# Transformer decoder with attention, a ternary feed-forward and routed experts

A Trainium2 kernel in Tile, and a series of changes to it. Each change is traced through the code, then its result is given.

The kernel keeps four batches of 512 tokens in the SBUF tiles `X` and runs self-attention, cross-attention, a ternary feed-forward, a second self-attention and a mixture of 16 experts over them. TensorE multiplies into PSUM tiles, ScalarE and VectorE evacuate and combine them, GpSimd scatters and gathers rows by index, and the other DMAs printed here start from the SP and ACT queues. In `experts`, the rows of each token's two experts are scattered into `xs`, in blocks of 128 rows per expert. A loop over the blocks computes each one and stores it in `ys`, and a final loop gathers the rows back, scales them and adds them to the shared expert's sum in `acc`. Dependencies tracked on tiles order writers and readers, while Python generators such as `shared` decide when a part's instructions are issued.

## The inputs

The reference program's inputs, by name, type and shape:

~~~text
x: float32 [4, 512, 512]
ctx_512: float32 [4, 512, 128]
L0_attn_Wq: float32 [512, 512]
L0_attn_bq: float32 [512]
L0_attn_Wk: float32 [512, 512]
L0_attn_bk: float32 [512]
L0_attn_Wv: float32 [512, 512]
L0_attn_bv: float32 [512]
L0_attn_Wo: float32 [512, 512]
L0_attn_bo: float32 [512]
L0_ffn_w_gate: float32 [2048, 512]
L0_ffn_w_up: float32 [2048, 512]
L0_ffn_w_down: float32 [512, 2048]
L1_attn_Wq: float32 [512, 512]
L1_attn_bq: float32 [512]
L1_attn_Wk: float32 [512, 512]
L1_attn_bk: float32 [512]
L1_attn_Wv: float32 [512, 512]
L1_attn_bv: float32 [512]
L1_attn_Wo: float32 [512, 512]
L1_attn_bo: float32 [512]
L1_xattn_Wq: float32 [128, 128]
L1_xattn_Wk: float32 [128, 128]
L1_xattn_gamma_raw: float32 []
L1_ffn_router_w: float32 [16, 512]
L1_ffn_router_bias: float32 [16]
L1_ffn_Wu: float32 [16, 512, 256]
L1_ffn_Wg: float32 [16, 512, 256]
L1_ffn_Wd: float32 [16, 256, 512]
L1_ffn_Su: float32 [1, 512, 512]
L1_ffn_Sg: float32 [1, 512, 512]
L1_ffn_Sd: float32 [1, 512, 512]
~~~

## The kernel

This version passes the check below. Parts that the changes do not touch are left out, as marked.

~~~python
import math
from contextlib import ExitStack, contextmanager, nullcontext
from itertools import chain, count
import numpy as np
import concourse.bass as bass
import concourse.tile as tile
from concourse import mybir
from concourse.bass import ts
from concourse.masks import make_causal_mask, make_identity
from concourse._compat import with_exitstack
F32 = mybir.dt.float32
BF16 = mybir.dt.bfloat16
U32 = mybir.dt.uint32
AF = mybir.ActivationFunctionType
ALU = mybir.AluOpType
AX = mybir.AxisListType
PSUM = bass.MemoryType.PSUM
P = 128
B, S, D = 4, 512, 512
NT = S // P
NK = D // P
NE = 16
NF = 2048
TOPK = max(1, int(S * 0.3))
NEG = -1e30
LOWEST = -3.4028235e38
LN_EPS = 1e-5
Q_EPS = 1e-5
MAGIC = 12582912.0
ORDER = mybir.DependencyInfo(mybir.DependencyClass.NoSync, mybir.DependencyReason.DATA)
SYNC = mybir.DependencyInfo(mybir.DependencyClass.Sync, mybir.DependencyReason.DATA)
@with_exitstack
def decoder_kernel(ctx: ExitStack, tc: tile.TileContext, a: dict, out: bass.AP):
    nc = tc.nc
    V, A, G, T = nc.vector, nc.scalar, nc.gpsimd, nc.tensor
    const = ctx.enter_context(tc.tile_pool(name="const", bufs=1))
    small = ctx.enter_context(tc.tile_pool(name="small", bufs=4))
    ps = {}
    @contextmanager
    def psum(pairs, tps, mms):
        with tc.tile_pool(name="ps_sc", bufs=pairs, space=PSUM) as sc, tc.tile_pool(
            name="ps_tp", bufs=tps, space=PSUM
        ) as tp, tc.tile_pool(name="ps_mm", bufs=mms, space=PSUM) as mm:
            ps.update(sc=sc, tp=tp, mm=mm)
            yield
    def psum_pair():
        return ps["sc"].tile([P, 2, 512], F32, tag="sc", name="sc")
    def psum_tp(dt=F32, n=4):
        return ps["tp"].tile([P, n, P], dt, tag="tp", name="tp")
    def psum_mm():
        return ps["mm"].tile([P, 512], F32, tag="mm", name="mm")
    ident = const.tile([P, P], F32, tag="ident", name="ident")
    make_identity(nc, ident)
    ident16 = const.tile([P, P], BF16, tag="ident16", name="ident16")
    make_identity(nc, ident16)
    mask16 = const.tile([P, P], BF16, tag="mask16", name="mask16")
    make_causal_mask(nc, mask16, NEG)
    eps_t = const.tile([P, 1], F32, tag="eps", name="eps_t")
    G.memset(eps_t, LN_EPS)
    ones = const.tile([P, P], F32, tag="ones", name="ones")
    G.memset(ones, 1.0)
    had = const.tile([P, P], F32, tag="had", name="had")
    nc.sync.dma_start(had, a["hadamard"])
    iota_i = const.tile([P, NE], mybir.dt.int32, tag="iotai", name="iota_i")
    G.iota(iota_i, pattern=[[1, NE]], base=0, channel_multiplier=0)
    iota = const.tile([P, NE], F32, tag="iota", name="iota")
    V.tensor_copy(iota, iota_i)
    thr = const.tile([P, B * NT], F32, tag="thr", name="thr")
    ctx_parts = [tc.dram_tile([P, B * S], BF16, name=f"ctx_part{k}") for k in range(3)]
    keys = [tc.dram_tile([P, 8, B * S], BF16, name=f"keys{k}") for k in range(2)]
    X = []
    for b in range(B):
        xb = const.tile([P, NT, D], F32, tag=f"x{b}", name=f"x{b}")
        X.append(xb)
    def load_x(b):
        nc.sync.dma_start(
            X[b], a["x"][ts(b, S), :].rearrange("(t p) d -> p t d", p=P)
        )
    def layernorm(b, x=None):
        x = X[b] if x is None else x
        st = small.tile([P, NT, 6], F32, tag="bst", name="bst")
        mv = small.tile([P, NT, 2], F32, tag="bmv", name="bmv")
        for i in range(NT):
            V.bn_stats(st[:, i, :], x[:, i, :])
            V.bn_aggr(mv[:, i, :], st[:, i, :])
        sd = small.tile([P, NT], F32, tag="bsd", name="bsd")
        A.activation(sd, mv[:, :, 1], AF.Sqrt, bias=eps_t)
        rs = small.tile([P, NT], F32, tag="brs", name="brs")
        V.reciprocal(rs, sd)
        for i in range(NT):
            V.tensor_scalar(
                x[:, i, :], x[:, i, :], mv[:, i, 0:1], rs[:, i : i + 1],
                ALU.subtract, ALU.mult,
            )
# ... lines 95 to 105 left out
    def self_attention(pre, first, background=lambda: None):
        HD, NG, NJ = 32, 4, 4
        scale = 1.0 / math.sqrt(HD)
        multiply, transpose = in_order()
        with tc.tile_pool(name=pre + "w", bufs=1) as wp, tc.tile_pool(
            name=pre + "qkv", bufs=2
        ) as qp, tc.tile_pool(name=pre + "o", bufs=2) as po:
            w = {}
            bias = {}
            for k in "qkvo":
                if k in "qk":
                    bias[k] = wp.tile([P, NK], F32, tag="b" + k, name=pre + "b" + k)
                    nc.scalar.dma_start(bias[k], a[f"{pre}_attn_b{k}"])
                else:
                    bias[k] = wp.tile([P, D], F32, tag="b" + k, name=pre + "b" + k)
# ... lines 121 to 123 left out
                w[k] = wp.tile([P, NK, D], F32, tag="w" + k, name=pre + "w" + k)
# ... lines 125 to 127 left out
            pick = wp.tile([P, P], BF16, tag="pick", name="pick")
# ... lines 129 to 131 left out
            PM = []
            late_keys = wp.tile([P, S], F32, tag="late", name="late_keys")
            G.memset(late_keys, 0.0)
            make_causal_mask(nc, late_keys[:, S - P :], NEG)
            VA = []
            for k in range(2):
                t = wp.tile([P, NT, NJ, 32], BF16, tag=f"pm{k}", name=f"pm{k}")
                G.memset(t, 0.0)
                PM.append(t)
                t = wp.tile([P, NT, 4 * NG, HD], F32, tag=f"va{k}", name=f"va{k}")
                VA.append(t)
            XT, Q, K, ST, NM, O, F = {}, {}, {}, {}, {}, {}, {}
            def load(b):
                XT[b] = qp.tile([P, NK, S], F32, tag="xt", name="xt")
                if first:
                    nc.sync.dma_start(
                        XT[b], a["xT"][:, ts(b, S)].rearrange("(c p) t -> p c t", p=P)
                    )
                    load_x(b)
            def turned(b, i):
                if not first:
                    tp = psum_tp()
                    for c in range(NK):
                        transpose(tp[:, c, :], X[b][:, i, ts(c, P)], ident)
                    A.copy(XT[b][:, :, ts(i, P)], tp)
                G.tensor_tensor(X[b][:, i, :], X[b][:, i, :], bias["o"], ALU.add)
            def project(b, f, k):
                xt = XT[b]
                if k == "q" and f == 0:
                    Q[b] = qp.tile([P, NK, S], F32, tag="qT", name="qT")
                    K[b] = qp.tile([P, NK, S], F32, tag="kT", name="kT")
# ... lines 163 to 187 left out
            def maxima(n, i):
                b, g = divmod(n, NG)
                if n not in ST:
                    ST[n] = po.tile([P, NT, NJ], F32, tag="st", name="st")
# ... lines 192 to 201 left out
                for r in range(NJ):
                    e = po.tile([P, m * P], BF16, tag="e", name="e")
# ... lines 204 to 207 left out
            def parts(n):
                st, pm = ST[n], PM[n % 2]
                rest = po.tile([P, NT, NJ], F32, tag="rest", name="rest")
                V.tensor_scalar(pm[:, :, :, 0], st, -1.0, None, ALU.mult)
                V.scalar_tensor_tensor(
                    rest, st, -1.0, pm[:, :, :, 0], ALU.mult, ALU.subtract
                )
                V.tensor_copy(pm[:, :, :, 1], rest)
                V.tensor_tensor(pm[:, :, :, 2], rest, pm[:, :, :, 1], ALU.subtract)
            def least(n):
                tp = psum_tp(BF16)
                for i in range(NT):
                    transpose(
                        tp[:, i, :], PM[n % 2][:, i].rearrange("p j e -> p (j e)"), ident16
                    )
                NM[n] = po.tile([P, S], BF16, tag="nmT", name="nmT")
                A.copy(NM[n], tp.rearrange("p i t -> p (i t)"))
            PR = {}
            def softmax(n, kb):
# ... lines 227 to 229 left out
                p = PR[n, kb] = po.tile(
# ... lines 231 to 247 left out
            def values(n):
                b, g = divmod(n, NG)
                o, t = psum_mm(), psum_tp().rearrange("p n t -> p (n t)")
                for to, left in ((t, None), (o, VA[b % 2])):
# ... lines 252 to 258 left out
                    u = po.tile([P, S], F32, tag="us" if left is None else "u", name="u", bufs=1)
# ... lines 260 to 263 left out
                if g == 0:
                    O[b] = po.tile([P, NG, S], F32, tag="oT", name="oT", bufs=1)
                F[n] = sums, u
            def finish(n):
                b, g = divmod(n, NG)
                sums, u = F.pop(n)
                for i in range(NT):
                    V.reciprocal(sums[:, ts(i, P)], sums[:, ts(i, P)])
                V.tensor_tensor(O[b][:, g, :], u, sums, ALU.mult)
            def output(b):
                x = X[b]
                st = small.tile([P, NT, 6], F32, tag="bst", name="bst")
                mv = small.tile([P, NT, 2], F32, tag="bmv", name="bmv")
# ... lines 277 to 288 left out
                sd = small.tile([P, NT], F32, tag="bsd", name="bsd")
                A.activation(sd, mv[:, :, 1], AF.Sqrt, bias=eps_t)
                rs = small.tile([P, NT], F32, tag="brs", name="brs")
# ... lines 292 to 304 left out
            def begin(n):
                for _, (f, k) in zip(range(n), begun):
                    for _ in project(0, f, k):
                        yield
                    yield
# ... lines 310 to 349 left out
    def in_order():
        last = []
        def pinned(op):
            def call(*args, **kw):
                ins = op(*args, **kw)
                if last:
                    tc.add_manual_dep(ins.ins, last[0].name, ORDER, reason="in_order")
                last[:] = [ins.ins]
            return call
        return pinned(T.matmul), pinned(T.transpose)
    XD, XG, XP = 16, 8, 8
    KPART = (0, 1, 2, 0, 1, 2, 0, 1)
    def split_context(pool):
        for b in range(B):
            ct = pool.tile([P, S], F32, tag="ct", name="ct")
            nc.sync.dma_start(ct, a["ctxT"][:, ts(b, S)])
            G.tensor_scalar(ct, ct, 0.25, None, ALU.mult)
            for k in range(3):
                c = pool.tile([P, S], BF16, tag=f"ct{k}", name=f"ct{k}")
# ... lines 369 to 377 left out
        one = pool.tile([P, S], BF16, tag="ct0", name="ct0")
# ... lines 379 to 389 left out
    def cross_attention(background):
        HD, NG, NJ, NP = XD, XG, 4, XP
        multiply, transpose = in_order()
        with tc.tile_pool(name="ck", bufs=1) as kp, tc.tile_pool(
            name="cx", bufs=2
        ) as xp, tc.tile_pool(name="cpt", bufs=3) as pt, tc.tile_pool(
            name="co", bufs=2
        ) as po:
            zero = kp.tile([P, D], F32, tag="zero", name="zero")
            G.memset(zero, 0.0)
            KS, KL, VA, XL = [], [], [], []
            for k in range(2):
                KS.append(kp.tile([P, NG, S], BF16, tag=f"ks{k}", name=f"ks{k}"))
                KL.append(kp.tile([P, NG, S], BF16, tag=f"kl{k}", name=f"kl{k}"))
                t = kp.tile([P, NT, NG, 32], F32, tag=f"va{k}", name=f"va{k}")
                V.memset(t, 1.0)
                VA.append(t)
            for k in range(3):
                t = kp.tile([P, NT, NJ, 32], BF16, tag=f"xl{k}", name=f"xl{k}")
                V.memset(t, 0.0)
                XL.append(t)
            def load(b):
                nc.sync.dma_start(KS[b % 2], keys[0][:, :, ts(b, S)])
                nc.sync.dma_start(KL[b % 2], keys[1][:, :, ts(b, S)])
                cv = xp.tile([P, NT, P], F32, tag="cv", name="cv")
# ... lines 415 to 420 left out
            def mine(n):
                b, g = divmod(n, NG)
                return X[b][:, :, g * NJ * HD : (g + 1) * NJ * HD].rearrange(
                    "p i (j e) -> p i j e", e=HD
                )
            XS, QS, QL, NM = {}, {}, {}, {}
            def split(n):
# ... lines 428 to 430 left out
                xs = XS[n] = xp.tile([P, NT, NJ, NP, HD], BF16, tag="xs", name="xs")
                QS[n] = xp.tile([P, NJ, NT, P], BF16, tag="qs", name="qs", bufs=4)
                rest = xp.tile([P, NT, NJ, HD], F32, tag="rest", name="rest")
# ... lines 434 to 441 left out
            def turn(n, h):
                tp = psum_tp(BF16, 8)
                for k in range(8):
                    j, i = divmod(k, NT)
                    transpose(
                        tp[:, k, :], XS[n][:, i, 2 * h + j].rearrange("p k e -> p (k e)"), ident16
                    )
                A.copy(QS[n][:, 2 * h : 2 * h + 2], tp.rearrange("p (j i) t -> p j i t", i=NT))
            def maxima(n, i, h):
                b, g = divmod(n, NG)
                if i == h == 0:
                    NM[n] = po.tile([P, NT, NJ], F32, tag="nm", name="nm")
# ... lines 454 to 468 left out
            def least(n):
                tp = psum_tp(BF16)
                for i in range(NT):
                    transpose(
                        tp[:, i, :], XL[n % 3][:, i].rearrange("p j e -> p (j e)"), ident16
                    )
                ql = QL[n] = xp.tile([P, NT * P], BF16, tag="ql", name="ql")
                A.copy(ql, tp.rearrange("p i t -> p (i t)"))
            def softmax(n, kb):
                b, g = divmod(n, NG)
                p = pt.tile([P, NJ, S], F32, tag="p", name="p")
# ... lines 480 to 494 left out
            def values(n, kb, o, p):
                b, g = divmod(n, NG)
                for j in range(NJ):
                    multiply(
                        o[32 * j : 32 * (j + 1), :], VA[b % 2][:, kb, g, :], p[:, j, :],
                        start=(kb == 0), stop=(kb == NT - 1),
                    )
            def finish(n, o):
                b, g = divmod(n, NG)
                oT = po.tile([P, S], F32, tag="oT", name="oT")
# ... lines 505 to 510 left out
                ri = small.tile([P, NT, NJ], F32, tag="ri", name="ri")
                V.reciprocal(ri, tv[:, :, :, HD])
                oc = po.tile([P, NT, NJ, HD], F32, tag="oc", name="oc")
# ... lines 514 to 556 left out
    def ternary(pool, stage, name, rows, cols):
        src = a[name].rearrange("(c p) o -> p c o", p=P)
        nc_, step = rows // P, 1024
        q = pool.tile([P, nc_, cols], BF16, tag=name, name=name + "_q")
# ... lines 561 to 565 left out
        def load(p):
            shape = src[:, p[0], p[1]].shape
            w = stage.tile(list(shape), F32, tag="w", name="w")
            nc.sync.dma_start(w, src[:, p[0], p[1]])
            return w
        def steps():
            part = small.tile([P, len(pieces)], F32, tag="wpart", name="wpart")
# ... lines 573 to 577 left out
            tot = small.tile([P, 1], F32, tag="wtot", name="wtot")
            V.tensor_reduce(tot, part, AX.X, ALU.add)
            yield
            ps = psum_tp().rearrange("p n t -> p (n t)")
            T.matmul(ps[:, :1], ones, tot, start=True, stop=True)
            V.tensor_scalar(mean, ps[:, :1], 1.0 / (rows * cols), Q_EPS, ALU.mult, ALU.max)
            inv = small.tile([P, 1], F32, tag="winv", name="winv")
            V.reciprocal(inv, mean)
            for p in pieces:
# ... lines 587 to 589 left out
                A.activation(q[:, p[0], p[1]], w, AF.Copy, bias=-MAGIC)
                yield
        mean = pool.tile([P, 1], F32, tag=name + "m", name=name + "_m")
        return q, mean, steps()
    def ffn0(gate, up, down):
        NC, H = NF // P, NF // 2
        c2 = float(np.float32(1.0 / np.sqrt(NF)))
        with tc.tile_pool(name="fx", bufs=2) as xp, tc.tile_pool(
            name="fh", bufs=3
        ) as hp, tc.tile_pool(name="fy", bufs=3) as yp:
            (wg, mg, _), (wu, mu, _), (wd, md, _) = gate, up, down
            pe, dve, act, pool = ({} for _ in range(4))
            def then(order, ins):
                if order:
                    tc.add_manual_dep(ins.ins, order[0].name, ORDER, reason="in_order")
                order[0] = ins.ins
            def v(op, *args):
                then(dve, getattr(V, op)(*args))
            def multiply(*args, **kw):
                then(pe, T.matmul(*args, **kw))
            def transpose(*args):
                then(pe, T.transpose(*args))
            def act_copy(*args):
                then(act, A.copy(*args))
            def act_fn(*args, **kw):
                then(act, A.activation(*args, **kw))
            def g(op, *args):
                then(pool, getattr(G, op)(*args))
            def part(t):
                return X[t // NT][:, t % NT, :]
            state = [{} for _ in range(B * NT)]
            def scales(m, r, c):
                v("tensor_scalar", m, m, c, Q_EPS, ALU.mult, ALU.max)
                v("reciprocal", r, m)
                v("tensor_scalar", r, r, 128.0, c, ALU.mult, ALU.mult)
            def largest(t):
                d = state[t]
                m = small.tile([P, 1], F32, tag="qm", name="qm")
                v("tensor_reduce", m, part(t), AX.X, ALU.max, True)
                d["r"] = small.tile([P, 1], F32, tag="qr", name="qr")
                scales(m, d["r"], 1.0)
                for k, w in (("sg", mg), ("su", mu)):
                    d[k] = small.tile([P, 1], F32, tag=k, name=k)
                    g("tensor_scalar", d[k], m, w, 1.0 / 128.0, ALU.mult, ALU.mult)
            def integers(t):
                d = state[t]
                tq = xp.tile([P, D], F32, tag="t", name="t")
                d["xq"] = xp.tile([P, D], BF16, tag="xq", name="xq")
                v("tensor_scalar", tq, part(t), d["r"], MAGIC, ALU.mult, ALU.add)
                v("tensor_scalar", d["xq"], tq, MAGIC, 127.0, ALU.subtract, ALU.min)
            def turned(t):
                d = state[t]
                tp = psum_tp(BF16)
                for c in range(NK):
                    transpose(tp[:, c, :], d["xq"][:, ts(c, P)], ident16)
                d["xqT"] = xp.tile([P, NK, P], BF16, tag="xqT", name="xqT")
                act_copy(d["xqT"], tp)
            def first(t, f):
                d = state[t]
                d[f] = pp = psum_pair()
                for j, w in enumerate((wg, wu)):
                    for c in range(NK):
                        multiply(
                            pp[:, j, :], d["xqT"][:, c, :], w[:, c, ts(f, 512)],
                            start=(c == 0), stop=(c == NK - 1),
                        )
                d["g"] = hp.tile([P, 512], F32, tag="g", name="g")
                act_fn(d["g"], pp[:, 0, :], AF.Silu, scale=d["sg"])
            def gated(t, f):
                d = state[t]
                d["h", f] = hp.tile([P, 512], F32, tag="h", name="h")
                v(
                    "scalar_tensor_tensor", d["h", f], d[f][:, 1, :], d["su"], d["g"],
                    ALU.mult, ALU.mult,
                )
            def by_feature(t, f):
                d = state[t]
                tp = psum_tp()
                for c in range(4):
                    transpose(tp[:, c, :], d["h", f][:, ts(c, P)], ident)
                d["hT", f] = hp.tile([P, 4, P], F32, tag="hT", name="hT")
                act_copy(d["hT", f], tp)
            def within(t, f):
                d = state[t]
                if f == 0:
                    d["y"] = yp.tile([P, NF], F32, tag="y", name="y")
                    d["z"] = yp.tile([P, NF], F32, tag="z", name="z")
                ph = psum_mm()
                for c in range(4):
                    multiply(ph[:, ts(c, P)], d["hT", f][:, c, :], had, start=True, stop=True)
                act_copy(d["y"][:, ts(f, 512)], ph)
            def level(t, n, half, on):
                d = state[t]
                src, dst = (d["y"], d["z"]) if n % 2 == 0 else (d["z"], d["y"])
                src, dst = (
                    x[:, ts(half, H)].rearrange("p (a s k) -> p a s k", s=2, k=P << n)
                    for x in (src, dst)
                )
                for k, op in enumerate((ALU.add, ALU.subtract)):
                    on("tensor_tensor", dst[:, :, k, :], src[:, :, 0, :], src[:, :, 1, :], op)
            def halves(t):
                y, z = state[t]["y"], state[t]["z"]
                v("tensor_tensor", y[:, :H], z[:, :H], z[:, H:], ALU.add)
                g("tensor_tensor", y[:, H:], z[:, :H], z[:, H:], ALU.subtract)
            def largest2(t):
                d = state[t]
                m = small.tile([P, 1], F32, tag="qm2", name="qm2")
                v("tensor_reduce", m, d["y"], AX.X, ALU.max, True)
                d["r2"] = small.tile([P, 1], F32, tag="qr2", name="qr2")
                scales(m, d["r2"], c2)
                d["sd"] = small.tile([P, 1], F32, tag="sd", name="sd")
                g("tensor_scalar", d["sd"], m, md, 1.0 / 128.0, ALU.mult, ALU.mult)
                act_fn(d["y"], d["y"], AF.Copy, bias=MAGIC, scale=d["r2"])
            def integers2(t):
                d = state[t]
                d["yq"] = hp.tile([P, NF], BF16, tag="yq", name="yq", bufs=2)
                v("tensor_scalar", d["yq"], d["y"], MAGIC, 127.0, ALU.subtract, ALU.min)
            def turned2(t):
                d = state[t]
                d["yqT"] = hp.tile([P, NC, P], BF16, tag="yqT", name="yqT", bufs=2)
                for half in range(2):
                    tp = psum_tp(BF16, 8)
                    for c in range(8):
                        transpose(tp[:, c, :], d["yq"][:, ts(8 * half + c, P)], ident16)
                    act_copy(d["yqT"][:, ts(half, 8), :], tp)
            def last(t):
                d = state[t]
                d["pd"] = psum_mm()
                for c in range(NC):
                    multiply(
                        d["pd"], d["yqT"][:, c, :], wd[:, c, :], start=(c == 0), stop=(c == NC - 1)
                    )
            def residual(t):
                d, x, (b, i) = state[t], part(t), divmod(t, NT)
                v("scalar_tensor_tensor", x, d["pd"], d["sd"], x, ALU.mult, ALU.add)
                if i == 0:
                    d["mv"] = small.tile([P, NT, 2], F32, tag="bmv", name="bmv")
                else:
                    d["mv"] = state[t - 1]["mv"]
                st = small.tile([P, 6], F32, tag="bst1", name="bst1")
                v("bn_stats", st, x)
                v("bn_aggr", d["mv"][:, i, :], st)
                if i == NT - 1:
                    sd = small.tile([P, NT], F32, tag="bsd", name="bsd")
                    act_fn(sd, d["mv"][:, :, 1], AF.Sqrt, bias=eps_t)
                    d["rs"] = sd
            def normalized(t):
                d = state[t]
                rs = small.tile([P, NT], F32, tag="brs", name="brs")
# ... lines 739 to 746 left out
            def at(q, behind, work, *args):
                t, f = divmod(q - behind, 4)
                if f == 0 and 0 <= t < total:
                    work(t, *args)
# ... lines 751 to 753 left out
            for q in range(4 * total + 17):
                if q < 4 * total:
                    first(*divmod(q, 4))
                if 1 <= q <= 4 * total:
                    by_feature(*divmod(q - 1, 4))
                if 2 <= q <= 4 * total + 1:
                    within(*divmod(q - 2, 4))
                at(q, -1, turned)
                at(q, 12, turned2)
# ... lines 763 to 773 left out
                at(q, 15, residual)
                t, f = divmod(q - 16, 4)
                if f == 0 and t >= 0 and t % NT == NT - 1:
                    normalized(t)
                if q < 4 * total:
                    gated(*divmod(q, 4))
    class Similarities:
        def __init__(self, pool):
            self.pool, self.b = pool, None
            self.w = []
            for k in "qk":
                w = pool.tile([P, P], F32, tag="sw" + k, name="sw" + k)
                nc.sync.dma_start(w, a[f"L1_xattn_W{k}"])
                self.w.append(w)
        def tile(self, b, i, tag="sim"):
            if self.b != b:
                self.b = b
                cT = self.pool.tile([P, S], F32, tag="scT", name="scT")
                nc.sync.dma_start(cT, a["ctxT"][:, ts(b, S)])
                self.qk = []
                for k in range(2):
                    ps = psum_tp().rearrange("p n t -> p (n t)")
                    T.matmul(ps, self.w[k], cT, start=True, stop=True)
                    t = self.pool.tile([P, S], F32, tag=f"sqk{k}", name=f"sqk{k}")
                    V.tensor_copy(t, ps)
                    self.qk.append(t)
            ps = psum_tp().rearrange("p n t -> p (n t)")
            T.matmul(ps, self.qk[0][:, ts(i, P)], self.qk[1], start=True, stop=True)
            s = self.pool.tile([P, S], F32, tag=tag, name=tag)
            A.activation(s, ps, AF.Copy, scale=float(np.float32(1.0 / (math.sqrt(32.0) * 4))))
            return s
    STEPS = 10
    proved = const.tile([P, B * NT], F32, tag="proved", name="proved")
    def select(sims, b, tiles):
# ... lines 808 to 810 left out
        s = [sims.tile(b, i, f"sim{i}") for i in tiles]
        def tile_(tag, *shape, bufs=1):
            return pool.tile([P, *shape], F32, tag=tag + key, name=tag + key, bufs=bufs)
        yield
        hi, lo = tile_("hi", n), tile_("lo", n)
        for k in range(n):
# ... lines 817 to 823 left out
        def signs(to, bias):
            for k in range(n):
                e = pool.tile([P, S], BF16, tag="junk", name="junk", bufs=2)
                A.activation(
                    e, s[k], AF.Sign, bias=bias[:, k : k + 1], accum_out=to[:, k : k + 1]
                )
        yield
        for step in range(STEPS):
            signs(c, mid)
# ... lines 833 to 836 left out
            G.tensor_tensor(mid, mid, d, ALU.add)
            yield
        G.tensor_scalar(w, w, 1.01, None, ALU.mult)
        G.tensor_tensor(mid, mid, w, ALU.subtract)
        signs(c, mid)
        m8 = tile_("m8", n, 8)
        for k in range(n):
            y = pool.tile([P, S], F32, tag="y", name="y")
            A.activation(y, s[k], AF.Relu, bias=mid[:, k : k + 1])
            V.scalar_tensor_tensor(y, y, -1e30, s[k], ALU.mult, ALU.add)
            V.max(m8[:, k, :], y)
        yield
        G.tensor_scalar(c, c, -0.5, TOPK - 1 - S / 2.0, ALU.mult, ALU.add)
        oh = tile_("oh", n, 8)
# ... lines 851 to 858 left out
        G.tensor_scalar(neg, thr[:, at], -1.0, None, ALU.mult)
        yield
        signs(c, neg)
        G.tensor_scalar(c, c, S - 2.0 * TOPK + 1, None, ALU.add)
# ... lines 863 to 866 left out
        G.tensor_tensor(proved[:, at], c, neg, ALU.mult)
        yield
    def select_again(sims):
        every = small.tile([P, 1], F32, tag="every", name="every")
        V.tensor_reduce(every, proved, AX.X, ALU.min)
        ps_ = psum_mm()
        T.matmul(ps_[:, :1], ones, every, start=True, stop=True)
        many = small.tile([1, 1], mybir.dt.int32, tag="many", name="many")
        V.tensor_copy(many, ps_[:1, :1])
        with tc.If(nc.values_load(many[:1, :1], min_val=0, max_val=P) < P):
            for b in range(B):
                for i in range(NT):
                    s = sims.tile(b, i)
                    for n in range((TOPK - 1) // 8 + 1):
                        m8 = small.tile([P, 8], F32, tag="m8", name="m8")
                        V.max(m8, s)
                        if n < (TOPK - 1) // 8:
                            V.match_replace(s, m8, s, LOWEST)
                    k = (TOPK - 1) % 8
                    V.tensor_copy(thr[:, b * NT + i : b * NT + i + 1], m8[:, k : k + 1])
    def mix_adjacency(b, sims, ap, half, rest):
        adj = ap.tile([P, NT, S], F32, tag="adj", name="adj")
        for i in range(NT):
            s = sims.tile(b, i)
            sg = ap.tile([P, S], F32, tag="sg", name="sg")
# ... lines 892 to 896 left out
        for i in range(NT):
            tp = psum_tp()
            for c in range(NT):
                T.transpose(tp[:, c, :], adj[:, c, ts(i, P)], ident)
            u = ap.tile([P, S], F32, tag="u", name="u")
            V.tensor_tensor(u, tp.rearrange("p c t -> p (c t)"), adj[:, i, :], ALU.add)
            V.tensor_scalar(u, u, half, None, ALU.mult)
            x = X[b][:, i, :]
            V.scalar_tensor_tensor(x, x, rest, u, ALU.mult, ALU.add)
        layernorm(b)
    F = 256
    TT = B * NT
    NB = (2 * B * S + NE * (P - 1)) // P
    NS = 3
    LS = -(-NB // NS)
    NBP = NS * LS
    def experts(xs, ys):
        with tc.tile_pool(name="mx", bufs=1) as xp:
            acc = [
                xp.tile([P, NT, D], F32, tag=f"acc{b}", name=f"acc{b}") for b in range(2)
            ] + X[2:]
            rw = xp.tile([P, NK, NE], F32, tag="rw", name="rw")
            nc.sync.dma_start(rw, a["router_w"].rearrange("(c p) e -> p c e", p=P))
            rb = xp.tile([P, NE], F32, tag="rb", name="rb")
            nc.sync.dma_start(rb, a["router_bias"].partition_broadcast(P))
            swu = xp.tile([P, NK, 2 * F], F32, tag="swu", name="swu")
            nc.sync.dma_start(swu, a["Su"].rearrange("(c p) f -> p c f", p=P))
            swg = xp.tile([P, NK, 2 * F], F32, tag="swg", name="swg")
            nc.sync.dma_start(swg, a["Sg"].rearrange("(c p) f -> p c f", p=P))
            swd = xp.tile([P, 2 * F // P, D], F32, tag="swd", name="swd")
            nc.sync.dma_start(swd, a["Sd"].rearrange("(c p) o -> p c o", p=P))
            ones16 = xp.tile([P, P], BF16, tag="ones16", name="ones16")
            G.memset(ones16, 1.0)
            lower = xp.tile([P, P], BF16, tag="lower", name="lower")
# ... lines 931 to 934 left out
            jidx_i = xp.tile([1, NBP], mybir.dt.int32, tag="jidxi", name="jidx_i")
            G.iota(jidx_i, pattern=[[1, NBP]], base=0, channel_multiplier=0)
            jidx = xp.tile([1, NBP], F32, tag="jidx", name="jidx")
            V.tensor_copy(jidx, jidx_i)
            oh = [xp.tile([P, TT, NE], F32, tag=f"oh{k}", name=f"oh{k}") for k in range(2)]
            sel16 = xp.tile([P, TT, NE], BF16, tag="sel16", name="sel16")
            wt = [xp.tile([P, TT], F32, tag=f"wt{k}", name=f"wt{k}") for k in range(2)]
            xT = []
            def route(b):
                pr = psum_mm()
                for c in range(NK):
                    T.matmul(
                        pr[:NE, :], rw[:, c, :], xT[b][:, c, :], start=(c == 0), stop=(c == NK - 1)
                    )
                lT = xp.tile([NE, S], F32, tag="lT", name="lT", bufs=2)
                A.copy(lT, pr[:NE, :])
                pl = psum_mm()
                lg = xp.tile([P, NT, NE], F32, tag="lg", name="lg", bufs=2)
                for i in range(NT):
                    T.transpose(pl[:, ts(i, NE)], lT[:, ts(i, P)], ident[:NE, :NE])
                V.tensor_copy(lg, pl[:, : NT * NE].rearrange("p (i e) -> p i e", e=NE))
                nm = small.tile([P, NT], F32, tag="rm", name="rm")
                V.tensor_reduce(nm, lg, AX.X, ALU.max)
                ex = xp.tile([P, NT, NE], F32, tag="ex", name="ex", bufs=2)
# ... lines 959 to 965 left out
                for i in range(NT):
                    t = b * NT + i
                    m8 = small.tile([P, 8], F32, tag="rm8", name="rm8")
                    V.max(m8, lg[:, i, :])
                    ix = small.tile([P, 8], U32, tag="rix", name="rix")
                    V.max_index(ix, m8, lg[:, i, :])
                    fx = small.tile([P, 8], F32, tag="rfx", name="rfx")
# ... lines 973 to 979 left out
                for k in range(2):
                    pk = xp.tile([P, NT, NE], F32, tag="pk", name="pk", bufs=2)
                    V.tensor_tensor(pk, oh[k][:, tb, :], ex, ALU.mult)
                    V.tensor_reduce(wt[k][:, tb], pk, AX.X, ALU.add)
                den = small.tile([P, NT], F32, tag="rden", name="rden")
# ... lines 985 to 988 left out
            def shared(b, acc):
                for half in range(2):
                    h = xp.tile([P, F // P, S], F32, tag="sh", name="sh", bufs=2)
                    for f in range(F // P):
                        col = ts(half * (F // P) + f, P)
                        pp = psum_pair()
                        for j, w in enumerate((swu, swg)):
                            for c in range(NK):
                                T.matmul(
                                    pp[:, j, :], w[:, c, col], xT[b][:, c, :],
                                    start=(c == 0), stop=(c == NK - 1),
                                )
                        s = xp.tile([P, S], F32, tag="ss", name="ss", bufs=2)
                        A.activation(s, pp[:, 0, :], AF.Silu)
                        V.tensor_tensor(h[:, f, :], pp[:, 1, :], s, ALU.mult)
                        yield
                    for k in range(NT // 2):
                        po = psum_pair()
                        for i in range(2):
                            for f in range(F // P):
                                T.matmul(
                                    po[:, i, :], h[:, f, ts(2 * k + i, P)],
                                    swd[:, half * (F // P) + f, :],
                                    start=(f == 0), stop=(f == F // P - 1),
                                )
                        two = slice(2 * k, 2 * k + 2)
                        V.tensor_tensor(
                            acc[:, two, :], po, (acc if half else X[b])[:, two, :], ALU.add
                        )
                        yield
            with tc.tile_pool(name="sims3", bufs=1) as sp, tc.tile_pool(name="adj", bufs=2) as ap:
                sims = Similarities(sp)
                select_again(sims)
                gam = sp.tile([P, 1], F32, tag="gam", name="gam")
                nc.sync.dma_start(gam, a["gamma"].partition_broadcast(P))
                A.activation(gam, gam, AF.Sigmoid)
                half = sp.tile([P, 1], F32, tag="half", name="half")
                V.tensor_scalar(half, gam, 0.5, None, ALU.mult)
                rest = sp.tile([P, 1], F32, tag="rest", name="rest")
                V.tensor_scalar(rest, gam, -1.0, 2.0, ALU.mult, ALU.add)
                for b in range(B):
                    mix_adjacency(b, sims, ap, half, rest)
                    t = xp.tile([P, NK, S], F32, tag=f"xT{b}", name=f"xT{b}")
                    transposed(b, t)
                    xT.append(t)
                    route(b)
            pc, pn = psum_mm(), psum_mm()
            cnt = pc[:, : TT * NE].rearrange("p (t e) -> p t e", e=NE)
            T.matmul(
# ... lines 1038 to 1050 left out
            nb = xp.tile([P, NE], F32, tag="nb", name="nb")
# ... lines 1052 to 1054 left out
            end = xp.tile([P, NE], F32, tag="end", name="end")
# ... lines 1056 to 1058 left out
            first = xp.tile([P, NE], F32, tag="first", name="first")
            V.tensor_tensor(first, end, nb, ALU.subtract)
            V.tensor_scalar(first, first, float(P), None, ALU.mult)
            row = xp.tile([P, TT, NE], F32, tag="row", name="row")
# ... lines 1063 to 1066 left out
            for k in range(2):
                r = xp.tile([P, TT, NE], F32, tag="prow", name="prow", bufs=2)
                V.tensor_tensor(r, row, oh[k], ALU.mult)
                pf = xp.tile([P, TT], F32, tag=f"pf{k}", name=f"pf{k}")
                V.tensor_reduce(pf, r, AX.X, ALU.add)
                pi = xp.tile([P, TT], U32, tag=f"pi{k}", name=f"pi{k}")
                V.tensor_copy(pi, pf)
                pos.append(pi)
            cmp = acc[1][0:1].rearrange("p i d -> p (i d)")[:, : NBP * NE]
            cmp = cmp.rearrange("p (j e) -> p j e", e=NE)
            V.tensor_tensor(
                cmp, end[0:1, :].unsqueeze(1).to_broadcast([1, NBP, NE]),
                jidx.unsqueeze(2).to_broadcast([1, NBP, NE]), ALU.is_le,
            )
            eb = xp.tile([1, NBP], F32, tag="eb", name="eb")
            V.tensor_reduce(eb, cmp, AX.X, ALU.add)
            V.tensor_scalar(eb, eb, NE - 1.0, None, ALU.min)
            ebi = xp.tile([1, NBP], mybir.dt.int32, tag="ebi", name="ebi")
            V.tensor_copy(ebi, eb)
            new = xp.tile([1, NBP], F32, tag="new", name="new")
            V.tensor_tensor(new[:, 1:], eb[:, 1:], eb[:, : NBP - 1], ALU.not_equal)
            newi = xp.tile([1, NBP], mybir.dt.int32, tag="newi", name="newi")
            V.tensor_copy(newi[:, 1:], new[:, 1:])
            sent = []
            for t in chain(range(2 * NT, TT), range(2 * NT)):
                b, i = divmod(t, NT)
                for k in range(2):
                    d = G.indirect_dma_start(
# ... lines 1095 to 1100 left out
            for b in range(3):
                for _ in shared(b, acc[b]):
                    pass
            with tc.tile_pool(name="mw", bufs=1) as wp, tc.tile_pool(name="mh", bufs=3) as hp:
                wug = [wp.tile([P, NK, 2, F], F32, tag=f"wug{s}", name=f"wug{s}") for s in range(NS)]
                wd = [wp.tile([P, F // P, D], F32, tag=f"wd{s}", name=f"wd{s}") for s in range(NS)]
                last = None
                for k in range(LS):
                    for s in range(NS):
                        j = s * LS + k
                        if j == NB:
                            continue
# ... lines 1113 to 1119 left out
                        for q, n in enumerate("ug"):
                            nc.sync.dma_start(
                                wug[s][:, :, q, :],
                                a["W" + n][bass.ds(e, 1)].rearrange("o (c p) f -> p (o c) f", p=P),
                                **kw,
# ... lines 1125 to 1128 left out
                        xb = hp.tile([P, D], F32, tag="xb", name="xb")
                        d = nc.sync.dma_start(xb, xs[ts(j, P), :])
                        for e in sent:
                            tc.add_manual_dep(d.ins, e.ins.name, SYNC, reason="all rows are there")
                        tp = psum_tp()
                        for c in range(NK):
                            T.transpose(tp[:, c, :], xb[:, ts(c, P)], ident)
                        xbT = hp.tile([P, NK, P], F32, tag="xbT", name="xbT")
                        V.tensor_copy(xbT, tp)
                        pp = psum_pair()
                        for c in range(NK):
                            T.matmul(
                                pp[:, 0, :], xbT[:, c, :], wug[s][:, c, :, :].rearrange("p q f -> p (q f)"),
                                start=(c == 0), stop=(c == NK - 1),
                            )
                        sl = hp.tile([P, F], F32, tag="sl", name="sl")
                        A.activation(sl, pp[:, 0, :F], AF.Silu)
                        h = hp.tile([P, F], F32, tag="h", name="h")
                        V.tensor_tensor(h, pp[:, 0, F:], sl, ALU.mult)
                        th = psum_mm()
                        for c in range(F // P):
                            T.transpose(th[:, ts(c, P)], h[:, ts(c, P)], ident)
                        hT = hp.tile([P, F // P, P], F32, tag="hT", name="hT")
                        A.copy(hT, th[:, :F].rearrange("p (c t) -> p c t", t=P))
                        for c in range(F // P):
                            T.matmul(
                                pp[:, 1, :], hT[:, c, :], wd[s][:, c, :],
                                start=(c == 0), stop=(c == F // P - 1),
                            )
                        yb = hp.tile([P, D], F32, tag="yb", name="yb")
                        A.copy(yb, pp[:, 1, :])
                        nc.scalar.dma_start(ys[ts(j, P), :], yb)
                rest = shared(B - 1, acc[B - 1])
                for b in range(B):
                    if b == B - 1:
                        for _ in rest:
                            pass
                    for i in range(NT):
                        t = b * NT + i
                        if t % 3 != 2:
                            next(rest, None)
                        for k in range(2):
                            y = hp.tile([P, D], F32, tag=("yg", "xb", "yb")[(2 * t + k) % 3], name="yg")
                            G.indirect_dma_start(
                                out=y, out_offset=None, in_=ys,
                                in_offset=bass.IndirectOffsetOnAxis(pos[k][:, t : t + 1], 0),
                            )
                            V.scalar_tensor_tensor(
                                acc[b][:, i, :], y, wt[k][:, t : t + 1], acc[b][:, i, :],
                                ALU.mult, ALU.add,
                            )
                    layernorm(b, acc[b])
                    nc.sync.dma_start(out[b].rearrange("(t p) d -> p t d", p=P), acc[b])
    xs = tc.dram_tile([NBP * P, D], F32, name="xs")
    ys = tc.dram_tile([NB * P, D], F32, name="ys")
    def selecting(batches, pool, before=()):
        sims = Similarities(pool)
        def alternate(b):
            halves = [select(sims, b, (0, 1)), select(sims, b, (2, 3))]
            while halves:
                for h in list(halves):
                    if next(h, halves) is halves:
                        halves.remove(h)
                    else:
                        yield
        steps = chain(before, chain.from_iterable(alternate(b) for b in batches))
        return steps, lambda: next(steps, None)
    with tc.tile_pool(name="sims", bufs=1) as mp:
        selection, background = selecting((0, 1), mp, split_context(mp))
        with psum(3, 1, 1):
            self_attention("L0", True, background)
            for _ in selection:
                pass
    with tc.tile_pool(name="tern", bufs=1) as qp:
        with tc.tile_pool(name="tst", bufs=2) as sp, psum(3, 1, 1):
# ... lines 1204 to 1207 left out
            def quantize():
                if next(calls) % 2:
                    next(weights, None)
            cross_attention(quantize)
            for _ in weights:
                pass
        with psum(2, 2, 2):
            ffn0(*ffn)
    with tc.tile_pool(name="sims2", bufs=1) as mp:
        selection, background = selecting((2, 3), mp)
        with psum(3, 1, 1):
            self_attention("L1", False, background)
            for _ in selection:
                pass
    with psum(2, 2, 2):
        experts(xs, ys)
def _laid_out(i):
    c = np.ascontiguousarray
# ... lines 1226 to 1248 left out
def kernel(**inputs):
# ... lines 1250 to 1254 left out
    for name, v in arrays.items():
        dt = mybir.dt.from_np(v.dtype)
        aps[name] = nc.dram_tensor(f"in_{name}", v.shape, dt, kind="ExternalInput").ap()
    out = nc.dram_tensor("out_0", (B, S, D), F32, kind="ExternalOutput").ap()
# ... lines 1259 to 1264 left out
~~~

## The check

Each version is built for the chip and then run in the instruction-level simulator with its race detector on. The run must end, and the outputs must be finite and agree with the reference within bounds. A version can fail by a data race (a PSUM bank conflict among them), a semaphore race, a deadlock, NaN or inf, wrong values, a read of memory that it has not written, or a refusal by the build. The simulator fills memory that was never written with NaN and refuses most reads of bytes that still belong to an earlier tile. Tile gives a tile its slot at its first write; tiles of one tag take their slots in the order in which the code first writes them, while other ready work may be reordered; a deadlock over slots is found when the kernel is built.

## Change 1, to the kernel above

~~~diff
--- before.py
+++ after.py
@@ -1099,8 +1099,7 @@
                         tc.declare_no_dep(d.ins, e.ins, reason="rows of their own")
                     sent.append(d)
             for b in range(3):
-                for _ in shared(b, acc[b]):
-                    pass
+                shared(b, acc[b])
             with tc.tile_pool(name="mw", bufs=1) as wp, tc.tile_pool(name="mh", bufs=3) as hp:
                 wug = [wp.tile([P, NK, 2, F], F32, tag=f"wug{s}", name=f"wug{s}") for s in range(NS)]
                 wd = [wp.tile([P, F // P, D], F32, tag=f"wd{s}", name=f"wd{s}") for s in range(NS)]
~~~

The change replaces the loop that iterates over `shared(b, acc[b])` for the first three batches with a plain call of `shared(b, acc[b])`. Two things are to be checked: whether the body of `shared` is executed at each place that calls it, and whether `acc[0]`, `acc[1]` and `acc[2]` hold the shared expert's sum before the gathered rows are added.

`shared` contains two `yield` statements, so a call of it builds a generator and executes none of its body until something iterates. The last batch has that: `rest` is advanced by `next(rest, None)` and drained by `for _ in rest:`. In the loop `for b in range(3):` the three generator objects are dropped, and no matmul or sum of theirs is issued.

`acc[0]` is the tile `acc0` of the pool `mx`. Before `layernorm`, its printed writers are the sum in `shared` and the `V.scalar_tensor_tensor` of the gather loop. With the first gone, the earliest access is that instruction at `t = 0`, which names `acc[b][:, i, :]` as output and as input. The tile gets its slot there, and the input bytes still belong to tiles of a pool closed earlier.

The simulator refuses this read; a chip would add stale data to `out[0]`. `acc[1]`, of which only partition 0 was written through `cmp`, and `acc[2]`, which is `X[2]` without the shared term, are faulty too, but the loop reaches `b = 0` first.

Verdict: it reads memory that it has not written, or goes out of bounds.

Result: the version read memory that it had not written, or went out of bounds.

~~~text
RuntimeError: Attempt to read data for sbuf tensor acc0_16984 (id: 2162) accessed memory that's potentially conflicting with
  - swq_12849 (line 785, id: 1560)
  - swk_12851 (line 785, id: 1561)
  - scT_14752 (line 791, id: 1852)
~~~

## Change 2, to the kernel above

~~~diff
--- before.py
+++ after.py
@@ -1001,7 +1001,6 @@
                         s = xp.tile([P, S], F32, tag="ss", name="ss", bufs=2)
                         A.activation(s, pp[:, 0, :], AF.Silu)
                         V.tensor_tensor(h[:, f, :], pp[:, 1, :], s, ALU.mult)
-                        yield
                     for k in range(NT // 2):
                         po = psum_pair()
                         for i in range(2):
@@ -1015,7 +1014,6 @@
                         V.tensor_tensor(
                             acc[:, two, :], po, (acc if half else X[b])[:, two, :], ALU.add
                         )
-                        yield
             with tc.tile_pool(name="sims3", bufs=1) as sp, tc.tile_pool(name="adj", bufs=2) as ap:
                 sims = Similarities(sp)
                 select_again(sims)
@@ -1099,8 +1097,7 @@
                         tc.declare_no_dep(d.ins, e.ins, reason="rows of their own")
                     sent.append(d)
             for b in range(3):
-                for _ in shared(b, acc[b]):
-                    pass
+                shared(b, acc[b])
             with tc.tile_pool(name="mw", bufs=1) as wp, tc.tile_pool(name="mh", bufs=3) as hp:
                 wug = [wp.tile([P, NK, 2, F], F32, tag=f"wug{s}", name=f"wug{s}") for s in range(NS)]
                 wd = [wp.tile([P, F // P, D], F32, tag=f"wd{s}", name=f"wd{s}") for s in range(NS)]
@@ -1158,17 +1155,12 @@
                         yb = hp.tile([P, D], F32, tag="yb", name="yb")
                         A.copy(yb, pp[:, 1, :])
                         nc.scalar.dma_start(ys[ts(j, P), :], yb)
-                rest = shared(B - 1, acc[B - 1])
+                shared(B - 1, acc[B - 1])
                 for b in range(B):
-                    if b == B - 1:
-                        for _ in rest:
-                            pass
                     for i in range(NT):
                         t = b * NT + i
-                        if t % 3 != 2:
-                            next(rest, None)
                         for k in range(2):
-                            y = hp.tile([P, D], F32, tag=("yg", "xb", "yb")[(2 * t + k) % 3], name="yg")
+                            y = hp.tile([P, D], F32, tag="yg", name="yg", bufs=4)
                             G.indirect_dma_start(
                                 out=y, out_offset=None, in_=ys,
                                 in_offset=bass.IndirectOffsetOnAxis(pos[k][:, t : t + 1], 0),
@@ -1180,7 +1172,7 @@
                     layernorm(b, acc[b])
                     nc.sync.dma_start(out[b].rearrange("(t p) d -> p t d", p=P), acc[b])
     xs = tc.dram_tile([NBP * P, D], F32, name="xs")
-    ys = tc.dram_tile([NB * P, D], F32, name="ys")
+    ys = tc.dram_tile([NBP * P, D], F32, name="ys")
     def selecting(batches, pool, before=()):
         sims = Similarities(pool)
         def alternate(b):
~~~

The change removes both `yield`s from `shared`, calls it plainly for every batch, gathers into four `yg` slots, and sizes `ys` by `NBP`. Two things are to be checked: whether every call of `shared` executes its whole body before `acc[b]` takes the gathered rows, and whether no index in `pos` reaches the rows of `ys` that the loop over `j` leaves unwritten.

With both `yield`s gone `shared` is an ordinary function, so each call issues its whole body: two halves, each with two products into `h` and two sums into `acc`. The calls for batches 0 to 2 stand before the expert loop, and `shared(B - 1, acc[B - 1])` stands before the gather loop. A gathered row enters through `V.scalar_tensor_tensor`, which reads the `acc[b][:, i, :]` that `V.tensor_tensor` wrote; the tracked dependency on that tile orders the two. Every batch has its shared sum first.

`NB` is (4,096 + 16 × 127) // 128 = 47 and `NBP` is 48. Sixteen counts that sum to 4,096, each rounded up to blocks of 128, fill no more than 47 blocks. `first` is `end` minus `nb`, times `P`, so every row number lies below 6,016. The loop stores blocks 0 to 46, so rows 6,016 to 6,143 of `ys` stay unwritten and unnamed.

The 32 gathers share four `yg` slots. Each `yg` tile has one reader, issued right after its gather, and that reader waits for no later gather, so a slot comes free for each later gather. The fourth slot adds 2 KiB per partition to `hp`, which brings the printed tiles of the open pools to about 206 KiB, below the about 208 KiB that the Trainium skill's page "SBUF — State Buffer" counts as usable.

Verdict: it passes the check.

Result: the version passed the check.

## Change 3, on top of change 2

~~~diff
--- before.py
+++ after.py
@@ -1001,6 +1001,7 @@
                         s = xp.tile([P, S], F32, tag="ss", name="ss", bufs=2)
                         A.activation(s, pp[:, 0, :], AF.Silu)
                         V.tensor_tensor(h[:, f, :], pp[:, 1, :], s, ALU.mult)
+                        yield
                     for k in range(NT // 2):
                         po = psum_pair()
                         for i in range(2):
@@ -1097,7 +1098,8 @@
                         tc.declare_no_dep(d.ins, e.ins, reason="rows of their own")
                     sent.append(d)
             for b in range(3):
-                shared(b, acc[b])
+                for _ in shared(b, acc[b]):
+                    pass
             with tc.tile_pool(name="mw", bufs=1) as wp, tc.tile_pool(name="mh", bufs=3) as hp:
                 wug = [wp.tile([P, NK, 2, F], F32, tag=f"wug{s}", name=f"wug{s}") for s in range(NS)]
                 wd = [wp.tile([P, F // P, D], F32, tag=f"wd{s}", name=f"wd{s}") for s in range(NS)]
~~~

The change puts one `yield` back into `shared`, after the product into `h`, and iterates over `shared(b, acc[b])` for the first three batches. Two things are to be checked: whether the loop over the first three batches runs `shared` to its end, and whether `shared(B - 1, acc[B - 1])` executes its body before the gathered rows are added to `acc[B - 1]`.

The loop `for b in range(3):` iterates over `shared(b, acc[b])`, and a `for` statement resumes a generator until its body returns. Each call suspends four times, once for each of two halves and two values of `f`. The sums into `acc` that follow the fourth suspension are issued when the loop resumes it once more. Batches 0, 1 and 2 are complete.

A single `yield` makes `shared` a generator function for every caller. The line `shared(B - 1, acc[B - 1])` before the gather loop is a bare call, so its object is discarded and neither the matmuls with `swu` and `swg` nor the sums are issued.

`acc[3]` is `X[3]`, by `+ X[2:]`, and holds the rows that `layernorm(b)` left at the end of `mix_adjacency`. Its bytes are written, so the reads are legal and finite. The gather loop adds two weighted rows per token, `layernorm(b, acc[b])` normalizes them and the DMA stores them in `out[3]`. All 512 tokens of the last batch lack the shared expert's term, so their values are wrong.

Verdict: it gives wrong values.

Result: the version gave wrong values.

~~~text
output 0 (4, 512, 512): relative error 2.394e-02 (under 2e-2 is asked for); farthest at (3, 448, 455): 0.4937855899333954 for 0.7404930591583252
~~~

## Change 4, to the kernel above

~~~diff
--- before.py
+++ after.py
@@ -1136,20 +1136,19 @@
                         xbT = hp.tile([P, NK, P], F32, tag="xbT", name="xbT")
                         V.tensor_copy(xbT, tp)
                         pp = psum_pair()
-                        for c in range(NK):
-                            T.matmul(
-                                pp[:, 0, :], xbT[:, c, :], wug[s][:, c, :, :].rearrange("p q f -> p (q f)"),
-                                start=(c == 0), stop=(c == NK - 1),
-                            )
+                        for n in range(2 * F // P):
+                            q, f = divmod(n, F // P)
+                            for c in range(NK):
+                                T.matmul(
+                                    pp[:, 0, ts(n, P)], wug[s][:, c, q, ts(f, P)], xbT[:, c, :],
+                                    start=(c == 0), stop=(c == NK - 1),
+                                )
                         sl = hp.tile([P, F], F32, tag="sl", name="sl")
                         A.activation(sl, pp[:, 0, :F], AF.Silu)
-                        h = hp.tile([P, F], F32, tag="h", name="h")
-                        V.tensor_tensor(h, pp[:, 0, F:], sl, ALU.mult)
-                        th = psum_mm()
-                        for c in range(F // P):
-                            T.transpose(th[:, ts(c, P)], h[:, ts(c, P)], ident)
                         hT = hp.tile([P, F // P, P], F32, tag="hT", name="hT")
-                        A.copy(hT, th[:, :F].rearrange("p (c t) -> p c t", t=P))
+                        V.tensor_tensor(
+                            hT.rearrange("p c t -> p (c t)"), pp[:, 0, F:], sl, ALU.mult
+                        )
                         for c in range(F // P):
                             T.matmul(
                                 pp[:, 1, :], hT[:, c, :], wd[s][:, c, :],
@@ -1168,7 +1167,7 @@
                         if t % 3 != 2:
                             next(rest, None)
                         for k in range(2):
-                            y = hp.tile([P, D], F32, tag=("yg", "xb", "yb")[(2 * t + k) % 3], name="yg")
+                            y = hp.tile([P, D], F32, tag="yg", name="yg", bufs=6)
                             G.indirect_dma_start(
                                 out=y, out_offset=None, in_=ys,
                                 in_offset=bass.IndirectOffsetOnAxis(pos[k][:, t : t + 1], 0),
~~~

The change swaps the operands of the up and gate matmuls so that `hT` is formed without transposes, and gathers into six `yg` slots. Two things are to be checked: whether the four accumulation groups in `pp[:, 0, :]` keep their sums when each begins with `start`, and whether the pool `hp` has room for six `yg` slots beside its other tags.

`pp[:, 0, :]` is 512 fp32 values, one 2 KiB bank, and the loop over `n` puts four groups of 128 columns into it, each of `NK` = 4 matmuls. Group `n` issues its last matmul before group `n + 1` issues the one with `start`, and since all of them write one bank of one tile, the tracked dependencies keep that order. The Trainium skill's page "PSUM — Partial Sum Buffer" says that such a start clears the bank's written bits and not its data, and that matmuls complete in program order. A finished group gets no further addition, so all four sums stand. Columns `:F` hold the up part and `F:` the gate part, features on partitions, which is the layout of `hT`.

In `hp`, dropping `h` frees 3 × 1 KiB and the three added `yg` slots take 3 × 2 KiB, so the pool goes from 33 to 36 KiB per partition. The printed tiles of `const`, `mx`, `mw` and `hp` come to about 204 KiB, and those of `small` to about 3 KiB. The Trainium skill's page "SBUF — State Buffer" counts about 208 KiB as usable. The slots fit.

Verdict: it passes the check.

Result: the version passed the check.

## Change 5, on top of change 4

~~~diff
--- before.py
+++ after.py
@@ -1001,7 +1001,6 @@
                         s = xp.tile([P, S], F32, tag="ss", name="ss", bufs=2)
                         A.activation(s, pp[:, 0, :], AF.Silu)
                         V.tensor_tensor(h[:, f, :], pp[:, 1, :], s, ALU.mult)
-                        yield
                     for k in range(NT // 2):
                         po = psum_pair()
                         for i in range(2):
@@ -1015,7 +1014,6 @@
                         V.tensor_tensor(
                             acc[:, two, :], po, (acc if half else X[b])[:, two, :], ALU.add
                         )
-                        yield
             with tc.tile_pool(name="sims3", bufs=1) as sp, tc.tile_pool(name="adj", bufs=2) as ap:
                 sims = Similarities(sp)
                 select_again(sims)
@@ -1099,8 +1097,7 @@
                         tc.declare_no_dep(d.ins, e.ins, reason="rows of their own")
                     sent.append(d)
             for b in range(3):
-                for _ in shared(b, acc[b]):
-                    pass
+                shared(b, acc[b])
             with tc.tile_pool(name="mw", bufs=1) as wp, tc.tile_pool(name="mh", bufs=3) as hp:
                 wug = [wp.tile([P, NK, 2, F], F32, tag=f"wug{s}", name=f"wug{s}") for s in range(NS)]
                 wd = [wp.tile([P, F // P, D], F32, tag=f"wd{s}", name=f"wd{s}") for s in range(NS)]
@@ -1108,8 +1105,6 @@
                 for k in range(LS):
                     for s in range(NS):
                         j = s * LS + k
-                        if j == NB:
-                            continue
                         with tc.issue_after(last.ins) if last else nullcontext():
                             e = nc.sync.value_load(ebi[0:1, j : j + 1], min_val=0, max_val=NE - 1)
                             kw = {}
@@ -1157,17 +1152,12 @@
                         yb = hp.tile([P, D], F32, tag="yb", name="yb")
                         A.copy(yb, pp[:, 1, :])
                         nc.scalar.dma_start(ys[ts(j, P), :], yb)
-                rest = shared(B - 1, acc[B - 1])
+                shared(B - 1, acc[B - 1])
                 for b in range(B):
-                    if b == B - 1:
-                        for _ in rest:
-                            pass
                     for i in range(NT):
                         t = b * NT + i
-                        if t % 3 != 2:
-                            next(rest, None)
                         for k in range(2):
-                            y = hp.tile([P, D], F32, tag="yg", name="yg", bufs=6)
+                            y = hp.tile([P, D], F32, tag="yg", name="yg", bufs=4)
                             G.indirect_dma_start(
                                 out=y, out_offset=None, in_=ys,
                                 in_offset=bass.IndirectOffsetOnAxis(pos[k][:, t : t + 1], 0),
@@ -1179,7 +1169,7 @@
                     layernorm(b, acc[b])
                     nc.sync.dma_start(out[b].rearrange("(t p) d -> p t d", p=P), acc[b])
     xs = tc.dram_tile([NBP * P, D], F32, name="xs")
-    ys = tc.dram_tile([NB * P, D], F32, name="ys")
+    ys = tc.dram_tile([NBP * P, D], F32, name="ys")
     def selecting(batches, pool, before=()):
         sims = Similarities(pool)
         def alternate(b):
~~~

The change removes the `yield`s from `shared` and calls it plainly, processes block `j == NB` too, sizes `ys` by `NBP`, and gathers into four `yg` slots. Two things are to be checked: whether every call of `shared` executes its whole body before `acc[b]` takes the gathered rows, and whether block `NB` may be read from `xs` and its results kept out of `out`.

`shared` has no `yield` left, so it is a plain function and each call issues both halves at once. Batches 0 to 2 are called before the expert loop and batch 3 before the gather loop. The last write is `V.tensor_tensor` into `acc[:, two, :]`; `V.scalar_tensor_tensor` reads the same tile afterwards, ordered by the tracked dependency. Each `yg` tile has that one reader, issued directly after its gather, so four slots turn over for 32 gathers.

`NB` is 47 and `NBP` is 48, so block 47 covers rows 6,016 to 6,143. `xs`, `ys`, `ebi` and `newi` all extend that far, and `eb` is limited to `NE - 1.0`, within the bounds of `value_load`. Rows of block 47 never scattered into read as zeros. The zeros pass through `xb`, `xbT`, `pp`, `hT` and `yb` of that trip alone and are stored in `ys[ts(j, P), :]`.

Sixteen counts summing to 4,096 round up to at most 47 blocks, so `pos` names no row from 6,016 on. Nothing of block 47 reaches `out`.

Verdict: it passes the check.

Result: the version passed the check.

## Change 6, on top of change 2

~~~diff
--- before.py
+++ after.py
@@ -1105,8 +1105,6 @@
                 for k in range(LS):
                     for s in range(NS):
                         j = s * LS + k
-                        if j == NB:
-                            continue
                         with tc.issue_after(last.ins) if last else nullcontext():
                             e = nc.sync.value_load(ebi[0:1, j : j + 1], min_val=0, max_val=NE - 1)
                             kw = {}
~~~

The change removes the `continue` for `j == NB`, so that the expert loop loads, computes and stores that block as well. Two things are to be checked: whether the rows of `xs` for block `NB` may be read and their results kept out of `out`, and whether `ebi`, `newi` and `ys` each extend to block `NB`.

`xs` has `NBP * P` = 6,144 rows, and block 47 covers the last 128 of them. Sixteen expert counts sum to 4,096, and rounding each up to blocks of 128 gives at most 47 blocks, so `pos` stays below row 6,016 and no scatter fills block 47. Its load is inside the tensor and brings zeros. The zeros pass through the trip's own `xb`, `xbT`, `pp`, `h`, `hT` and `yb` and are stored in `ys` rows 6,016 to 6,143. The gathers use the same `pos` and name none of those rows. The trip is the last, `k` = 15 and `s` = 2, so its weights serve no other block, and the next group in its PSUM pair begins with `start`.

`ebi` and `newi` are `[1, NBP]`, 48 entries. `V.tensor_copy(ebi, eb)` writes all of `ebi`, and `newi[:, 1:]` includes entry 47. `eb` is limited to 15, which is the `max_val` of `value_load`. `ys` has `NBP * P` rows in the version it starts from, so the store of block 47 ends at its last row.

Verdict: it passes the check.

Result: the version passed the check.

## Change 7, to the kernel above

~~~diff
--- before.py
+++ after.py
@@ -1001,7 +1001,6 @@
                         s = xp.tile([P, S], F32, tag="ss", name="ss", bufs=2)
                         A.activation(s, pp[:, 0, :], AF.Silu)
                         V.tensor_tensor(h[:, f, :], pp[:, 1, :], s, ALU.mult)
-                        yield
                     for k in range(NT // 2):
                         po = psum_pair()
                         for i in range(2):
~~~

The change removes the `yield` after the product into `h` in `shared` and keeps the one after each sum into `acc`, so each step covers more work. Two things are to be checked: whether every caller of `shared` still runs it to its end before its `acc[b]` takes gathered rows, and whether the longer steps find free `psum_pair`, `sh` and `ss` slots.

One `yield` remains after each sum into `acc`, so `shared` is still a generator, with 2 halves × 2 values of `k` = 4 suspensions. `for _ in shared(b, acc[b]):` drains it for batches 0 to 2. `rest` is resumed at `t` = 0, 1, 3 and 4 for its four steps; the call of `next(rest, None)` at `t` = 6 runs it past its last `yield` without issuing anything, and it and all later calls return `None`. `for _ in rest:` at `b == B - 1` stands before the gathers of batch 3, which begin at `t` = 12. Every `acc[b]` is complete first.

The first step of a half now draws three pairs, two `pp` and one `po`, from the two slots of `psum(2, 2, 2)`. The third draw needs the first `pp` released; its readers, `A.activation` and the product into `h`, are issued before `po`. `ss` has two slots, and each `s` ends with that product. `sh` has two slots, one per half, each released by the matmuls into `po`. All these readers precede the next draw and wait for nothing after it, so every slot comes free.

Verdict: it passes the check.

Result: the version passed the check.

## Change 8, on top of change 4

~~~diff
--- before.py
+++ after.py
@@ -1157,17 +1157,12 @@
                         yb = hp.tile([P, D], F32, tag="yb", name="yb")
                         A.copy(yb, pp[:, 1, :])
                         nc.scalar.dma_start(ys[ts(j, P), :], yb)
-                rest = shared(B - 1, acc[B - 1])
+                shared(B - 1, acc[B - 1])
                 for b in range(B):
-                    if b == B - 1:
-                        for _ in rest:
-                            pass
                     for i in range(NT):
                         t = b * NT + i
-                        if t % 3 != 2:
-                            next(rest, None)
                         for k in range(2):
-                            y = hp.tile([P, D], F32, tag="yg", name="yg", bufs=6)
+                            y = hp.tile([P, D], F32, tag="yg", name="yg", bufs=4)
                             G.indirect_dma_start(
                                 out=y, out_offset=None, in_=ys,
                                 in_offset=bass.IndirectOffsetOnAxis(pos[k][:, t : t + 1], 0),
~~~

The change replaces the stepwise iteration of `rest` with one call of `shared(B - 1, acc[B - 1])` before the gather loop, and reduces the `yg` slots from six to four. Two things are to be checked: whether each `yg` slot is released before a later gather reuses it, and whether that call puts the shared expert's sum into `acc[B - 1]` before `layernorm` reads it.

Each gather writes one `yg` tile, and the `V.scalar_tensor_tensor` directly after it is that tile's only reader. It needs the gathered row, `wt[k]` and `acc[b]`, none of which depends on a later gather. The fifth gather therefore waits for the first reader and then proceeds, so four slots serve all 32 gathers.

`shared` in the version it starts from contains two `yield` statements. The line `shared(B - 1, acc[B - 1])` is a bare call: it creates a generator, drops it and issues no matmul, no `Silu` and no sum. The loop over `rest`, which iterated it for batch 3, is gone, and `for _ in shared(b, acc[b]):` covers only batches 0 to 2.

`acc[3]` is `X[3]`, taken from `X[2:]`, which `layernorm(b)` in `mix_adjacency` wrote. The reads are therefore legal and finite. The gather loop adds the routed experts' rows to it, `layernorm(b, acc[b])` normalizes that sum, and it is stored in `out[3]`. The shared expert's term is missing for all 512 tokens of the last batch, so those values are wrong.

Verdict: it gives wrong values.

Result: the version gave wrong values.

~~~text
output 0 (4, 512, 512): relative error 2.394e-02 (under 2e-2 is asked for); farthest at (3, 448, 455): 0.493785560131073 for 0.7404930591583252
~~~
